# A change to a kernel

A Trainium2 kernel in Tile for eight cores. Each change is traced through the code before it is run; then its result is given, and at the end why.

## The inputs

From the reference program:

~~~python
kernel_name = 'mk_xattn_ffn_d1_seqx_r4_a539ad'
_drawn_inputs = setup_float32
def setup_float32(seed: int=0):
    np.random.seed(seed)
    _w = jnp.asarray
    def _rec_inputs():
        import jax
        import jax.numpy as jnp
        _rk = jax.random.key(0)
        x = 0.0003765 + 1 * jax.random.normal(jax.random.fold_in(_rk, 1), (8, 256, 512), jnp.float32)
        _lenS = 256 - jax.random.randint(jax.random.fold_in(_rk, 7), (8,), 0, max(1, 256 // 4) + 1, jnp.int32)
        _lenS2 = 256 - jax.random.randint(jax.random.fold_in(_rk, 8), (8,), 0, max(1, 256 // 4) + 1, jnp.int32)
        _ctx_2048P = jax.random.normal(jax.random.fold_in(_rk, 11), (8, 16, 512), jnp.float32)
        _ctx_2048c = jax.random.dirichlet(jax.random.fold_in(_rk, 511), 0.3 * jnp.ones((16,), jnp.float32), (8, 256))
        _ctx_2048t = jnp.einsum('bsk,bkd->bsd', _ctx_2048c, _ctx_2048P)
        _ctx_2048t = _ctx_2048t * jax.lax.rsqrt(jnp.mean(jnp.square(_ctx_2048t)) + 1e-12) * 0.953939
        ctx_2048 = -0.000292821 + 1.00034 * (_ctx_2048t + 0.3 * jax.random.normal(jax.random.fold_in(_rk, 611), (8, 256, 512), jnp.float32))
        return (x, ctx_2048)
    x, ctx_2048 = _rec_inputs()
    def _L0_xattn_setup():
        import jax, jax.numpy as jnp
        import numpy as np
        key = jax.random.key(0)
        k1, k2, k3, k4, k5 = jax.random.split(key, 5)
        B, D_MODEL, L = (2, 256, 512)
        HEAD_DIM = 8
        H = D_MODEL // HEAD_DIM
        return {'k': jax.random.normal(k1, (B, D_MODEL, L), dtype=jnp.float32), 'v': jax.random.normal(k2, (B, D_MODEL, L), dtype=jnp.float32), 'q': jax.random.normal(k3, (B, D_MODEL, L), dtype=jnp.float32), 'ssm_kernel': jax.random.normal(k4, (H, L), dtype=jnp.float32), 'D': jax.random.normal(k5, (H,), dtype=jnp.float32), 'head_dim': HEAD_DIM}
    _L0_xattn_all = _L0_xattn_setup()
    _L0_xattn_in = {k: v for k, v in _L0_xattn_all.items() if k in ('ssm_kernel', 'D')}
    del _L0_xattn_all
    def _L0_ffn_setup():
        import jax, jax.numpy as jnp
        import numpy as np
        HIDDEN = 512
        INTER = 2048
        BATCH, LOCAL_SEQ = (2, 1024)
        key = jax.random.key(0)
        k1, k2, k3 = jax.random.split(key, 3)
        h_shard = jax.random.normal(k1, (BATCH, LOCAL_SEQ, HIDDEN), dtype=jnp.float32)
        w_gate_up = jax.random.normal(k2, (2 * INTER, HIDDEN), dtype=jnp.float32) * 0.02
        w_down = jax.random.normal(k3, (HIDDEN, INTER), dtype=jnp.float32) * 0.02
        return {'h_shard': h_shard, 'w_gate_up': w_gate_up, 'w_down': w_down}
    _L0_ffn_all = _L0_ffn_setup()
    _L0_ffn_in = {k: v for k, v in _L0_ffn_all.items() if k in ('w_gate_up', 'w_down')}
    del _L0_ffn_all
    return {'x': x, 'ctx_2048': ctx_2048, 'L0_xattn_ssm_kernel': _L0_xattn_in['ssm_kernel'], 'L0_xattn_D': _L0_xattn_in['D'], 'L0_ffn_w_gate_up': _L0_ffn_in['w_gate_up'], 'L0_ffn_w_down': _L0_ffn_in['w_down']}
def setup_float32(seed=0):
    import zlib
    import numpy as np
    out = dict(_drawn_inputs(seed))
    spreads = {}
    factors = {'L0_ffn_w_gate_up': 8.0, 'L0_ffn_w_down': 8.0}
    for name, (base, spread) in spreads.items():
        noise = np.random.default_rng([zlib.crc32(name.encode()), seed]).standard_normal(out[name].shape)
        drawn = base * np.exp(spread * noise) if base else spread * noise
        out[name] = jnp.asarray(drawn.astype(out[name].dtype))
    for name, factor in factors.items():
        out[name] = (out[name] * factor).astype(out[name].dtype)
    return out
def setup_inputs():
    return {k: jnp.asarray(v).astype(jnp.bfloat16) for k, v in setup_float32(0).items()}
~~~

## The kernel

This version passes the check below.

~~~python
import concourse.bass as bass
from concourse import mybir
from concourse.masks import make_identity
BF16 = mybir.dt.bfloat16
F32 = mybir.dt.float32
ALU = mybir.AluOpType
ACTF = mybir.ActivationFunctionType
EPS = 1e-5
GROUPS = [list(range(8))]
def input_shard_spec():
    ax = ("core_a", "core_b", "hbm")
    return {
        "x": (None, ax, None),
        "ctx_2048": (None, ax, None),
        "L0_xattn_ssm_kernel": (ax, None),
        "L0_xattn_D": (ax,),
        "L0_ffn_w_gate_up": (ax, None),
        "L0_ffn_w_down": (None, ax),
    }
def raw(ap, offset, dims):
    return bass.AP(tensor=ap.tensor, offset=ap.offset + offset, ap=[list(ap.ap[0])] + dims)
def kernel(tc, ins, outs):
    nc = tc.nc
    out = outs[0]
    x = ins["x"][:, :, :].rearrange("(t b) q l -> t q b l", t=2)
    ctx = ins["ctx_2048"][:, :, :].rearrange("(t b) q l -> t q b l", t=2)
    sk, dd = ins["L0_xattn_ssm_kernel"], ins["L0_xattn_D"]
    wgu = ins["L0_ffn_w_gate_up"][:, :].rearrange("(c p) h -> c p h", p=128)
    wd = ins["L0_ffn_w_down"][:, :].rearrange("(c p) i -> p c i", p=128)
    E = mybir.EngineType
    with tc.manual_schedule(engines={E.PE, E.Activation, E.DVE, E.Pool, E.SP}), tc.sbuf_pool(name="sbuf", bufs=1) as sb, tc.psum_pool(name="psum", bufs=1) as ps, \
            tc.tile_pool(name="dram", bufs=1, space=bass.MemoryType.DRAM) as dr:
        def tile(name, shape, dt=BF16, **kw):
            return sb.tile(shape, dt, name=name, **kw)
        def bank(name, shape, dt, tag, bufs):
            return ps.tile(shape, dt, name=name, tag=tag, bufs=bufs)
        ident = tile("ident", [128, 128])
        ctx_sb = [tile(f"ctx{t}", [128, 512]) for t in range(2)]
        x_sb = [tile(f"x{t}", [128, 512]) for t in range(2)]
        wg_sb = [tile(f"wg{c}", [128, 512]) for c in range(4)]
        wd_sb = tile("wd_sb", [128, 4, 256])
        d_bc = tile("d_bc", [128, 4])
        zero = tile("zero", [128, 512])
        pad = dr.tile([4, 256], BF16, name="pad")
        toepA = tile("toepA", [128, 4, 384])
        toep0 = tile("toep0", [128, 4, 128])
        mhalf = tile("mhalf", [128, 1], F32)
        scr = tile("scr", [128, 1])
        z4 = tile("z4", [4, 128])
        nc.vector.memset(z4[:], 0.0)
        nc.vector.memset(zero[:], 0.0)
        nc.scalar.dma_start(out=pad[:, 0:128], in_=z4[:])
        nc.sync.dma_start(out=ctx_sb[0][:], in_=ctx[0])
        nc.sync.dma_start(out=pad[:, 128:256], in_=sk[:, 0:128])
        nc.sync.dma_start(out=x_sb[0][:], in_=x[0])
        ska = sk[:]
        nc.sync.dma_start(out=toepA[:], in_=bass.AP(tensor=ska.tensor, offset=ska.offset + 1,
                                                    ap=[[1, 128], [512, 4], [1, 384]]))
        nc.sync.dma_start(out=wg_sb[0][:], in_=wgu[0])
        pa = pad[:]
        nc.sync.dma_start(out=toep0[:], in_=bass.AP(tensor=pa.tensor, offset=pa.offset + 1,
                                                    ap=[[1, 128], [256, 4], [1, 128]]))
        nc.sync.dma_start(out=ctx_sb[1][:], in_=ctx[1])
        nc.sync.dma_start(out=wg_sb[1][:], in_=wgu[1])
        nc.sync.dma_start(out=x_sb[1][:], in_=x[1])
        for c in range(2, 4):
            nc.sync.dma_start(out=wg_sb[c][:], in_=wgu[c])
        nc.sync.dma_start(out=wd_sb[:], in_=wd)
        nc.scalar.activation(scr[:], zero[:, 0:1], ACTF.Silu)
        make_identity(nc, ident[:])
        nc.gpsimd.memset(mhalf[:], -0.5)
        nc.gpsimd.dma_start(out=d_bc[:], in_=bass.AP(tensor=dd[:].tensor, offset=dd[:].offset, ap=[[0, 128], [1, 4]]))
        wp = bank("wp", [128, 512], F32, "yp", 3)
        for _ in range(6):
            nc.tensor.matmul(wp[:], zero[:, 0:128], zero[:], start=True, stop=True)
        wgT = [tile(f"wgT{c}", [128, 4, 128]) for c in range(4)]
        wdT = tile("wdT", [128, 2, 512])
        wgA = [tile(f"wgA{c}", [128, 8, 512]) for c in range(4)]
        wdA = tile("wdA", [128, 8, 1024])
        cols = [(0, 0, 512), (1, 0, 256), (1, 256, 256)]
        every = [tile(f"every{k}", [128, 8, n]) for k, (_, _, n) in enumerate(cols)]
        fin = [tile(f"fin{k}", [128, n]) for k, (_, _, n) in enumerate(cols)]
        k2 = [tile(f"k2_{t}", [128, 16, 64]) for t in range(2)]
        q2 = [tile(f"q2_{t}", [128, 16, 64]) for t in range(2)]
        kv = [tile(f"kv_{t}", [128, 16, 144]) for t in range(2)]
        x2 = [tile(f"x2_{t}", [128, 512], F32) for t in range(2)]
        xnT = [tile(f"xnT_{t}", [128, 4, 128]) for t in range(2)]
        hT = [tile(f"hT_{t}", [128, 16, 128]) for t in range(2)]
        with tc.collective(replica_groups=GROUPS, sems=8,
                           shared_outs=[a[:] for a in wgA] + [wdA[:]] + [e[:] for e in every]) as cc:
            def broadcast(k, dst, src):
                inc = cc.remote_dma_broadcast_einops(dst, src, remote_sem=cc.sems[k], repeat="R p f -> S p R f")
                cc.wait_inc(cc.sems[k], inc, acquire=[dst])
            def transpose4(src):
                pt = bank("pt", [128, 4, 128], BF16, "mix", 3)
                for b in range(4):
                    nc.tensor.transpose(pt[:, b, :], src(b), ident[:])
                return pt
            def rstd(stats, tag):
                mv = tile(f"mv{tag}", [128, 2], F32)
                ve = tile(f"ve{tag}", [128, 1], F32)
                rs = tile(f"rs{tag}", [128, 1], F32)
                nc.vector.bn_aggr(out=mv[:], in_=stats)
                nc.vector.tensor_scalar(out=ve[:], in0=mv[:, 1:2], scalar1=EPS, scalar2=None, op0=ALU.add)
                nc.gpsimd.tensor_tensor(out=rs[:], in0=ve[:], in1=mhalf[:], op=ALU.pow)
                return mv, rs
            V, A, G = nc.vector, nc.scalar, nc.gpsimd
            S = {}
            def k_rev(t, eng):
                S["cr", t] = tile(f"cr{t}", [128, 4, 128])
                eng.tensor_copy(out=S["cr", t][:], in_=raw(ctx_sb[t][:], 127, [[128, 4], [-1, 128]]))
            def k_tr(t):
                pt = transpose4(lambda b: S["cr", t][:, b, :])
                S["k", t] = pt[:].rearrange("p a (h e) -> p (a h) e", h=4)
            def k_main(t):
                V.tensor_copy(out=k2[t][:, :, 0:32], in_=S["k", t])
            def k_dup(t):
                A.copy(out=k2[t][:, :, 32:48], in_=S["k", t][:, :, 0:16])
            def k_sq(t):
                A.activation(kv[t][:, :, 0:32], k2[t][:, :, 0:32], ACTF.Square)
            def k_mul(t, d, eng):
                n = 32 if d < 4 else 16
                eng.tensor_mul(out=kv[t][:, :, d * 32:d * 32 + n], in0=k2[t][:, :, 0:n], in1=k2[t][:, :, d * 4:d * 4 + n])
            def q_stats(t):
                st = tile(f"sta{t}", [128, 6], F32)
                V.bn_stats(out=st[:], in_=x_sb[t][:])
                S["q", t] = rstd(st[:], f"a{t}")
            def q_norm(t):
                mv, rs = S["q", t]
                S["qn", t] = tile(f"qn{t}", [128, 512])
                V.tensor_scalar(out=S["qn", t][:], in0=x_sb[t][:], scalar1=mv[:, 0:1], scalar2=rs[:],
                                op0=ALU.subtract, op1=ALU.mult)
            def q_tr(t):
                pt = transpose4(lambda b: S["qn", t][:, b * 128:(b + 1) * 128])
                S["qt", t] = pt[:].rearrange("p a (h e) -> p (a h) e", h=4)
            def q_copy(t, half, copy):
                copy(out=q2[t][:, :, half * 32:half * 32 + 32], in_=S["qt", t])
            def w_tr(c):
                S["w", c] = transpose4(lambda b: wg_sb[c][:, b * 128:(b + 1) * 128])
            def w_send(c):
                A.copy(out=wgT[c][:], in_=S["w", c][:])
                broadcast(c, wgA[c][:], wgT[c][:].rearrange("p a b -> p (a b)"))
            def wd_tr(i):
                S["wd", i] = transpose4(lambda b: wd_sb[:, b, i * 128:(i + 1) * 128])
            def wd_copy(i):
                A.copy(out=wdT[:, i], in_=S["wd", i][:].rearrange("p a b -> p (a b)"))
            def wd_send():
                broadcast(4, wdA[:], wdT[:].rearrange("p a b -> p (a b)"))
            def toep_diag():
                dI = tile("dI", [128, 4, 128])
                d3 = raw(d_bc[:], 0, [[1, 4], [0, 128]])
                V.tensor_mul(out=dI[:], in0=raw(ident[:], 127, [[0, 4], [-1, 128]]), in1=d3)
                S["dI"] = dI
            def toep_add():
                V.tensor_add(out=toep0[:], in0=toep0[:], in1=S["dI"][:])
            def conv(t, lb, part):
                if part != 1:
                    S["yp", t, lb] = []
                for hp in range(2):
                    if part != 1:
                        S["yp", t, lb].append(bank("yp", [128, 2, 144], F32, "yp", 3))
                    yp = S["yp", t, lb][hp]
                    for hh in range(2):
                        h = hp * 2 + hh
                        for s in range(lb + 1):
                            if (s == lb and part == 0) or (s < lb and part == 1):
                                continue
                            w = toep0[:, h, :] if s == lb else toepA[:, h, (lb - s - 1) * 128:(lb - s) * 128]
                            nc.tensor.matmul(yp[:, hh, :], w, kv[t][:, s * 4 + h, :], start=(hh == 0 and s == 0), stop=(s == lb),
                                             skip_group_check=True)
            def evac(t, lb):
                ys = tile("ys", [128, 4, 4, 48], tag="ys", bufs=3)
                y4 = tile("y4", [128, 4, 16], tag="y4", bufs=3)
                S["y", t, lb] = ys, y4
                for hp in range(2):
                    yp = S["yp", t, lb][hp]
                    hs = slice(2 * hp, 2 * hp + 2)
                    v = yp[:, :, 0:128].rearrange("p h (d e) -> p h d e", d=4)
                    A.copy(out=ys[:, hs, :, 16:48], in_=v)
                    A.copy(out=ys[:, hs, 1:4, 4:16], in_=v[:, :, 1:4, 20:32])
                    A.copy(out=y4[:, hs, :], in_=yp[:, :, 128:144])
            def prod(t, lb):
                ys, y4 = S["y", t, lb]
                pr = tile("pr", [128, 8, 128], tag="pr", bufs=3)
                S["pr", t, lb] = pr
                q, y, z, p = q2[t][:, lb * 4:lb * 4 + 4, :], ys[:], y4[:], pr[:]
                V.tensor_mul(out=raw(p, 0, [[128, 4], [32, 4], [1, 32]]),
                             in0=raw(q, 32, [[-4, 4], [64, 4], [1, 32]]),
                             in1=raw(y, 16, [[44, 4], [192, 4], [1, 32]]))
                V.tensor_mul(out=raw(p, 640, [[128, 3], [32, 4], [1, 32]]),
                             in0=raw(q, 4, [[4, 3], [64, 4], [1, 32]]),
                             in1=raw(y, 64, [[48, 3], [192, 4], [1, 32]]))
                V.tensor_mul(out=raw(p, 512, [[32, 4], [16, 2], [1, 16]]),
                             in0=raw(q, 16, [[64, 4], [16, 2], [1, 16]]),
                             in1=raw(z, 0, [[16, 4], [0, 2], [1, 16]]))
            def acc_x(t, half):
                S["acc", t, half] = bank("acc", [128, 256], F32, "acc", 2)
                nc.tensor.matmul(S["acc", t, half][:], ident[:], x_sb[t][:, half * 256:(half + 1) * 256],
                                 start=True, stop=False, skip_group_check=True)
            def red(t, lb):
                acc, col = S["acc", t, lb // 2], (lb % 2) * 128
                for m in range(8):
                    nc.tensor.matmul(acc[:, col:col + 128], S["pr", t, lb][:, m, :], ident[:], start=False,
                                     stop=(m == 7), skip_group_check=True)
            def n_stats(t, half):
                if ("st", t) not in S:
                    S["st", t] = tile(f"stb{t}", [128, 2, 6], F32)
                V.bn_stats(out=S["st", t][:, half, :], in_=S["acc", t, half][:])
            def n_rstd(t):
                S["n", t] = rstd(S["st", t][:], f"b{t}")
            def n_norm(t):
                mv, rs = S["n", t]
                nm = tile(f"nm{t}", [128, 1], F32)
                xn = tile(f"xn{t}", [128, 512])
                S["xn", t] = xn
                V.scalar_tensor_tensor(out=nm[:], in0=mv[:, 0:1], scalar=-1.0, in1=rs[:], op0=ALU.mult, op1=ALU.mult)
                A.activation(xn[:, 256:512], S["acc", t, 1][:], ACTF.Identity, bias=nm[:], scale=rs[:])
                V.tensor_scalar(out=xn[:, 0:256], in0=S["acc", t, 0][:], scalar1=mv[:, 0:1], scalar2=rs[:],
                                op0=ALU.subtract, op1=ALU.mult)
            def n_tr(t):
                pt = transpose4(lambda b: S["xn", t][:, b * 128:(b + 1) * 128])
                A.copy(out=xnT[t][:, 0:2], in_=pt[:, 0:2])
                V.tensor_copy(out=xnT[t][:, 2:4], in_=pt[:, 2:4])
            def n_keep(t):
                for half in range(2):
                    A.copy(out=x2[t][:, half * 256:(half + 1) * 256], in_=S["acc", t, half][:])
            def gate_up(t, g):
                c, gp = g // 2, g % 2
                gu = bank("gu", [128, 2, 2, 128], F32, "mix", 3)
                for u in range(2):
                    for j in range(2):
                        for hb in range(4):
                            nc.tensor.matmul(gu[:, u, j, :], wgA[c][:, 2 * gp + j + 4 * u, hb * 128:(hb + 1) * 128],
                                             xnT[t][:, hb, :], start=(hb == 0), stop=(hb == 3))
                sg = tile("sg", [128, 2, 128], tag="sg", bufs=3)
                A.activation(sg[:], gu[:, 0], ACTF.Silu)
                s = c * 4 + gp * 2
                V.tensor_mul(out=hT[t][:, s:s + 2, :], in0=sg[:], in1=gu[:, 1])
            def down(k):
                t, lo, n = cols[k]
                dn = bank("dn", [128, n], F32, "acc", 2)
                for s in range(16):
                    ib = (s % 4) * 4 + s // 4
                    o = (ib % 2) * 512 + lo
                    nc.tensor.matmul(dn[:], hT[t][:, s, :], wdA[:, ib // 2, o:o + n], start=(s == 0), stop=(s == 15))
                V.tensor_add(out=fin[k][:], in0=dn[:], in1=x2[t][:, lo:lo + n])
                broadcast(5 + k, every[k][:], fin[k][:])
                dst = out[t * 4:t * 4 + 4, :, lo:lo + n].rearrange("b (r q) l -> q b r l", r=8)
                nc.sync.dma_start(out=dst, in_=every[k][:])
            k_rev(0, V)
            k_tr(0)
            k_main(0)
            k_dup(0)
            k_sq(0)
            k_mul(0, 4, G)
            q_stats(0)
            k_mul(0, 1, V)
            toep_diag()
            k_mul(0, 2, V)
            k_mul(0, 3, V)
            w_tr(0)
            conv(0, 3, 0)
            q_norm(0)
            w_send(0)
            toep_add()
            q_tr(0)
            conv(0, 3, 1)
            q_copy(0, 0, V.tensor_copy)
            q_copy(0, 1, V.tensor_copy)
            acc_x(0, 1)
            acc_x(0, 0)
            k_rev(1, G)
            evac(0, 3)
            conv(0, 2, 2)
            prod(0, 3)
            evac(0, 2)
            k_tr(1)
            conv(0, 1, 2)
            red(0, 3)
            k_main(1)
            prod(0, 2)
            evac(0, 1)
            conv(0, 0, 2)
            red(0, 2)
            prod(0, 1)
            k_mul(1, 4, G)
            n_stats(0, 1)
            evac(0, 0)
            k_dup(1)
            red(0, 1)
            w_tr(1)
            w_send(1)
            prod(0, 0)
            k_sq(1)
            red(0, 0)
            k_mul(1, 1, V)
            n_stats(0, 0)
            n_rstd(0)
            k_mul(1, 3, G)
            k_mul(1, 2, V)
            q_stats(1)
            n_norm(0)
            w_tr(2)
            n_tr(0)
            n_keep(0)
            w_send(2)
            gate_up(0, 0)
            w_tr(3)
            w_send(3)
            gate_up(0, 1)
            conv(1, 3, 2)
            evac(1, 3)
            q_norm(1)
            q_tr(1)
            q_copy(1, 0, A.copy)
            q_copy(1, 1, A.copy)
            acc_x(1, 1)
            acc_x(1, 0)
            gate_up(0, 2)
            prod(1, 3)
            conv(1, 2, 2)
            evac(1, 2)
            gate_up(0, 3)
            prod(1, 2)
            conv(1, 1, 2)
            evac(1, 1)
            red(1, 3)
            gate_up(0, 4)
            prod(1, 1)
            conv(1, 0, 2)
            evac(1, 0)
            red(1, 2)
            n_stats(1, 1)
            gate_up(0, 5)
            prod(1, 0)
            red(1, 1)
            red(1, 0)
            n_stats(1, 0)
            n_rstd(1)
            wd_tr(0)
            wd_copy(0)
            wd_tr(1)
            wd_copy(1)
            wd_send()
            gate_up(0, 6)
            n_norm(1)
            gate_up(0, 7)
            n_tr(1)
            n_keep(1)
            down(0)
            for g in range(8):
                gate_up(1, g)
            down(1)
            down(2)
~~~

## The check

Each version is built for the chip and then run in the instruction-level simulator with its race detector on. The run must end, and the outputs must be finite and agree with the reference within bounds. A version can fail by a data race, a semaphore race, a deadlock, NaN or inf, wrong values, a read of memory that it has not written, or a refusal by the build. The simulator fills memory that was never written with NaN and refuses most reads of bytes that still belong to an earlier tile. Tile gives a tile its slot at its first write; tiles of one tag take their slots in the order in which the code first writes them, while other ready work may be reordered; a deadlock over slots is found when the kernel is built.

## Change 1, to the kernel above

~~~diff
--- before.py
+++ after.py
@@ -47,32 +47,32 @@
         mhalf = tile("mhalf", [128, 1], F32)
         scr = tile("scr", [128, 1])
         z4 = tile("z4", [4, 128])
-        nc.vector.memset(z4[:], 0.0)
+        nc.gpsimd.memset(z4[:], 0.0)
         nc.vector.memset(zero[:], 0.0)
-        nc.scalar.dma_start(out=pad[:, 0:128], in_=z4[:])
+        ska, pa = sk[:], pad[:]
         nc.sync.dma_start(out=ctx_sb[0][:], in_=ctx[0])
         nc.sync.dma_start(out=pad[:, 128:256], in_=sk[:, 0:128])
         nc.sync.dma_start(out=x_sb[0][:], in_=x[0])
-        ska = sk[:]
+        nc.sync.dma_start(out=wg_sb[0][:], in_=wgu[0])
         nc.sync.dma_start(out=toepA[:], in_=bass.AP(tensor=ska.tensor, offset=ska.offset + 1,
                                                     ap=[[1, 128], [512, 4], [1, 384]]))
-        nc.sync.dma_start(out=wg_sb[0][:], in_=wgu[0])
-        pa = pad[:]
-        nc.sync.dma_start(out=toep0[:], in_=bass.AP(tensor=pa.tensor, offset=pa.offset + 1,
-                                                    ap=[[1, 128], [256, 4], [1, 128]]))
+        nc.gpsimd.dma_start(out=pad[:, 0:128], in_=z4[:])
+        make_identity(nc, ident[:])
+        nc.gpsimd.dma_start(out=d_bc[:], in_=bass.AP(tensor=dd[:].tensor, offset=dd[:].offset, ap=[[0, 128], [1, 4]]))
+        nc.gpsimd.memset(mhalf[:], -0.5)
+        nc.scalar.activation(scr[:], zero[:, 0:1], ACTF.Silu)
+        nc.scalar.dma_start(out=toep0[:], in_=bass.AP(tensor=pa.tensor, offset=pa.offset + 1,
+                                                      ap=[[1, 128], [256, 4], [1, 128]]))
+        nc.sync.dma_start(out=wg_sb[1][:], in_=wgu[1])
         nc.sync.dma_start(out=ctx_sb[1][:], in_=ctx[1])
-        nc.sync.dma_start(out=wg_sb[1][:], in_=wgu[1])
-        nc.sync.dma_start(out=x_sb[1][:], in_=x[1])
         for c in range(2, 4):
             nc.sync.dma_start(out=wg_sb[c][:], in_=wgu[c])
+        nc.sync.dma_start(out=x_sb[1][:], in_=x[1])
         nc.sync.dma_start(out=wd_sb[:], in_=wd)
-        nc.scalar.activation(scr[:], zero[:, 0:1], ACTF.Silu)
-        make_identity(nc, ident[:])
-        nc.gpsimd.memset(mhalf[:], -0.5)
-        nc.gpsimd.dma_start(out=d_bc[:], in_=bass.AP(tensor=dd[:].tensor, offset=dd[:].offset, ap=[[0, 128], [1, 4]]))
         wp = bank("wp", [128, 512], F32, "yp", 3)
-        for _ in range(6):
-            nc.tensor.matmul(wp[:], zero[:, 0:128], zero[:], start=True, stop=True)
+        def warm(n, cols=512):
+            for _ in range(n):
+                nc.tensor.matmul(wp[:, 0:cols], zero[:, 0:128], zero[:, 0:cols], start=True, stop=True)
         wgT = [tile(f"wgT{c}", [128, 4, 128]) for c in range(4)]
         wdT = tile("wdT", [128, 2, 512])
         wgA = [tile(f"wgA{c}", [128, 8, 512]) for c in range(4)]
@@ -137,19 +137,19 @@
                 copy(out=q2[t][:, :, half * 32:half * 32 + 32], in_=S["qt", t])
             def w_tr(c):
                 S["w", c] = transpose4(lambda b: wg_sb[c][:, b * 128:(b + 1) * 128])
-            def w_send(c):
-                A.copy(out=wgT[c][:], in_=S["w", c][:])
+            def w_send(c, copy):
+                copy(out=wgT[c][:], in_=S["w", c][:])
                 broadcast(c, wgA[c][:], wgT[c][:].rearrange("p a b -> p (a b)"))
             def wd_tr(i):
                 S["wd", i] = transpose4(lambda b: wd_sb[:, b, i * 128:(i + 1) * 128])
-            def wd_copy(i):
-                A.copy(out=wdT[:, i], in_=S["wd", i][:].rearrange("p a b -> p (a b)"))
+            def wd_copy(i, copy):
+                copy(out=wdT[:, i], in_=S["wd", i][:].rearrange("p a b -> p (a b)"))
             def wd_send():
                 broadcast(4, wdA[:], wdT[:].rearrange("p a b -> p (a b)"))
             def toep_diag():
                 dI = tile("dI", [128, 4, 128])
                 d3 = raw(d_bc[:], 0, [[1, 4], [0, 128]])
-                V.tensor_mul(out=dI[:], in0=raw(ident[:], 127, [[0, 4], [-1, 128]]), in1=d3)
+                G.tensor_mul(out=dI[:], in0=raw(ident[:], 127, [[0, 4], [-1, 128]]), in1=d3)
                 S["dI"] = dI
             def toep_add():
                 V.tensor_add(out=toep0[:], in0=toep0[:], in1=S["dI"][:])
@@ -169,30 +169,32 @@
                             nc.tensor.matmul(yp[:, hh, :], w, kv[t][:, s * 4 + h, :], start=(hh == 0 and s == 0), stop=(s == lb),
                                              skip_group_check=True)
             def evac(t, lb):
-                ys = tile("ys", [128, 4, 4, 48], tag="ys", bufs=3)
-                y4 = tile("y4", [128, 4, 16], tag="y4", bufs=3)
-                S["y", t, lb] = ys, y4
+                ys = tile("ys", [128, 4, 4, 48], tag="ys", bufs=4)
+                S["y", t, lb] = ys
                 for hp in range(2):
                     yp = S["yp", t, lb][hp]
                     hs = slice(2 * hp, 2 * hp + 2)
                     v = yp[:, :, 0:128].rearrange("p h (d e) -> p h d e", d=4)
                     A.copy(out=ys[:, hs, :, 16:48], in_=v)
                     A.copy(out=ys[:, hs, 1:4, 4:16], in_=v[:, :, 1:4, 20:32])
-                    A.copy(out=y4[:, hs, :], in_=yp[:, :, 128:144])
+            def prod4(t, lb):
+                pr = tile("pr", [128, 8, 128], tag="pr", bufs=5)
+                S["pr", t, lb] = pr
+                q = q2[t][:, lb * 4:lb * 4 + 4, :]
+                for hp in range(2):
+                    V.tensor_mul(out=raw(pr[:], 512 + hp * 64, [[32, 2], [16, 2], [1, 16]]),
+                                 in0=raw(q, hp * 128 + 16, [[64, 2], [16, 2], [1, 16]]),
+                                 in1=raw(S["yp", t, lb][hp][:], 128, [[144, 2], [0, 2], [1, 16]]))
             def prod(t, lb):
-                ys, y4 = S["y", t, lb]
-                pr = tile("pr", [128, 8, 128], tag="pr", bufs=3)
-                S["pr", t, lb] = pr
-                q, y, z, p = q2[t][:, lb * 4:lb * 4 + 4, :], ys[:], y4[:], pr[:]
+                ys = S["y", t, lb]
+                pr = S["pr", t, lb]
+                q, y, p = q2[t][:, lb * 4:lb * 4 + 4, :], ys[:], pr[:]
                 V.tensor_mul(out=raw(p, 0, [[128, 4], [32, 4], [1, 32]]),
                              in0=raw(q, 32, [[-4, 4], [64, 4], [1, 32]]),
                              in1=raw(y, 16, [[44, 4], [192, 4], [1, 32]]))
                 V.tensor_mul(out=raw(p, 640, [[128, 3], [32, 4], [1, 32]]),
                              in0=raw(q, 4, [[4, 3], [64, 4], [1, 32]]),
                              in1=raw(y, 64, [[48, 3], [192, 4], [1, 32]]))
-                V.tensor_mul(out=raw(p, 512, [[32, 4], [16, 2], [1, 16]]),
-                             in0=raw(q, 16, [[64, 4], [16, 2], [1, 16]]),
-                             in1=raw(z, 0, [[16, 4], [0, 2], [1, 16]]))
             def acc_x(t, half):
                 S["acc", t, half] = bank("acc", [128, 256], F32, "acc", 2)
                 nc.tensor.matmul(S["acc", t, half][:], ident[:], x_sb[t][:, half * 256:(half + 1) * 256],
@@ -247,108 +249,120 @@
                 broadcast(5 + k, every[k][:], fin[k][:])
                 dst = out[t * 4:t * 4 + 4, :, lo:lo + n].rearrange("b (r q) l -> q b r l", r=8)
                 nc.sync.dma_start(out=dst, in_=every[k][:])
+            VC, AC, GC = V.tensor_copy, A.copy, G.tensor_copy
+            warm(5)
             k_rev(0, V)
             k_tr(0)
+            q_stats(0)
+            toep_diag()
             k_main(0)
             k_dup(0)
+            warm(4)
+            k_mul(0, 4, G)
             k_sq(0)
-            k_mul(0, 4, G)
-            q_stats(0)
-            k_mul(0, 1, V)
-            toep_diag()
-            k_mul(0, 2, V)
-            k_mul(0, 3, V)
+            for d in (1, 2, 3):
+                k_mul(0, d, V)
             w_tr(0)
+            w_send(0, AC)
             conv(0, 3, 0)
             q_norm(0)
-            w_send(0)
+            w_tr(1)
+            w_send(1, AC)
+            q_tr(0)
             toep_add()
-            q_tr(0)
             conv(0, 3, 1)
-            q_copy(0, 0, V.tensor_copy)
-            q_copy(0, 1, V.tensor_copy)
+            q_copy(0, 0, VC)
+            q_copy(0, 1, VC)
+            k_rev(1, G)
+            w_tr(2)
+            w_send(2, AC)
+            k_tr(1)
+            evac(0, 3)
             acc_x(0, 1)
             acc_x(0, 0)
-            k_rev(1, G)
-            evac(0, 3)
             conv(0, 2, 2)
+            k_main(1)
+            prod4(0, 3)
             prod(0, 3)
             evac(0, 2)
-            k_tr(1)
             conv(0, 1, 2)
-            red(0, 3)
-            k_main(1)
+            k_dup(1)
+            prod4(0, 2)
             prod(0, 2)
             evac(0, 1)
+            red(0, 3)
             conv(0, 0, 2)
+            prod4(0, 1)
+            prod(0, 1)
             red(0, 2)
-            prod(0, 1)
+            evac(0, 0)
+            n_stats(0, 1)
             k_mul(1, 4, G)
-            n_stats(0, 1)
-            evac(0, 0)
-            k_dup(1)
+            w_tr(3)
+            prod4(0, 0)
+            k_sq(1)
+            prod(0, 0)
             red(0, 1)
-            w_tr(1)
-            w_send(1)
-            prod(0, 0)
-            k_sq(1)
+            q_stats(1)
+            k_mul(1, 1, V)
+            k_mul(1, 3, G)
+            k_mul(1, 2, V)
+            q_norm(1)
+            q_tr(1)
             red(0, 0)
-            k_mul(1, 1, V)
             n_stats(0, 0)
             n_rstd(0)
-            k_mul(1, 3, G)
-            k_mul(1, 2, V)
-            q_stats(1)
+            w_send(3, AC)
+            conv(1, 3, 2)
+            q_copy(1, 0, VC)
+            q_copy(1, 1, VC)
             n_norm(0)
-            w_tr(2)
+            evac(1, 3)
             n_tr(0)
+            prod4(1, 3)
             n_keep(0)
-            w_send(2)
+            conv(1, 2, 2)
             gate_up(0, 0)
-            w_tr(3)
-            w_send(3)
-            gate_up(0, 1)
-            conv(1, 3, 2)
-            evac(1, 3)
-            q_norm(1)
-            q_tr(1)
-            q_copy(1, 0, A.copy)
-            q_copy(1, 1, A.copy)
             acc_x(1, 1)
             acc_x(1, 0)
+            evac(1, 2)
+            prod(1, 3)
+            prod4(1, 2)
+            conv(1, 1, 2)
+            gate_up(0, 1)
+            evac(1, 1)
+            prod4(1, 1)
+            prod(1, 2)
+            conv(1, 0, 2)
+            red(1, 3)
+            wd_tr(0)
+            wd_copy(0, AC)
+            prod(1, 1)
             gate_up(0, 2)
-            prod(1, 3)
-            conv(1, 2, 2)
-            evac(1, 2)
-            gate_up(0, 3)
-            prod(1, 2)
-            conv(1, 1, 2)
-            evac(1, 1)
-            red(1, 3)
-            gate_up(0, 4)
-            prod(1, 1)
-            conv(1, 0, 2)
             evac(1, 0)
             red(1, 2)
             n_stats(1, 1)
-            gate_up(0, 5)
+            wd_tr(1)
+            wd_copy(1, AC)
+            wd_send()
+            prod4(1, 0)
             prod(1, 0)
+            gate_up(0, 3)
             red(1, 1)
             red(1, 0)
+            gate_up(0, 4)
             n_stats(1, 0)
             n_rstd(1)
-            wd_tr(0)
-            wd_copy(0)
-            wd_tr(1)
-            wd_copy(1)
-            wd_send()
+            gate_up(0, 5)
+            n_norm(1)
             gate_up(0, 6)
-            n_norm(1)
-            gate_up(0, 7)
             n_tr(1)
             n_keep(1)
+            gate_up(0, 7)
+            for g in range(4):
+                gate_up(1, g)
             down(0)
-            for g in range(8):
+            for g in range(4, 8):
                 gate_up(1, g)
             down(1)
             down(2)
~~~

### Trace

1. The diff by hunk.
 - The z4 memset and the `pad[:, 0:128]` DMA go to the Pool queue. The toep0 load goes to the Activation queue, and the loads of wg, ctx and x are reordered. `warm` writes wp (tag yp).
 - `w_send` and `wd_copy` take a copy function, and `toep_diag` moves to Pool.
 - `evac` loses y4, and ys has 4 slots. The new `prod4` makes slice m=4 of pr from the yp banks on the Vector engine, and pr has 5 slots.
 - The main sequence is reordered, which affects tags yp (3), mix (3), acc (2), ys, pr and sg.

2. Is pad complete before toep0 reads it? Its halves are written by `nc.sync.dma_start(out=pad[:, 128:256], ...)` and `nc.gpsimd.dma_start(out=pad[:, 0:128], in_=z4[:])`. Both stand before the scalar-queue read, so Tile sees two read-after-write edges on the DRAM tile. The Trainium skill says that queues do not order DMAs and that the completion semaphore does, and Tile makes those waits. `pa = pad[:]` is taken before the first write, but it is only an address pattern. The furthest element is 1+127+768+127 = 1023 of 1024. z4 is memset before its DMA, on Pool.

3. Early operands. `zero` is memset on Vector before the Silu and before `warm(5)`. ident, mhalf and d_bc are written on Pool before `q_stats(0)` and `toep_diag`. x_sb[1] arrives later, but `q_stats(1)` and `acc_x(1, *)` wait on it as data. wp is never read.

4. Is `G.tensor_mul` in `toep_diag` legal? All its operands are bf16 in SBUF, and partitions come from dim 0. Its patterns are [0,4],[-1,128] from offset 127 and [1,4],[0,128], which stay inside 128 and 4 elements. No PSUM is touched. `toep_add` precedes `conv(0, 3, 1)`, the first use of toep0 as weights; `conv(0, 3, 0)` skips s == lb.

5. Do the `prod4` indices match the removed multiply? Head h = 2hp+hh.
 - Output: 512+64hp+32hh equals the old 512+32h.
 - q: 128hp+64hh+16 equals 64h+16.
 - y: yp is [128, 2, 144], so offset 128 with step 144 gives columns 128:144 of each head, the columns once copied to y4.
 For hp=1, hh=1, the output is 608..639, which ends slice 4. The other two multiplies in `prod` cover 0..511 and 640..1023. Every `red` therefore reads 1024 written elements, provided that both calls come first.
 They do: prod4/prod for (0,3), (0,2), (0,1), (0,0), (1,3), (1,2), (1,1) and (1,0) each precede the matching red, and each prod4 precedes its prod, so `S["pr", t, lb]` exists.

6. Is `prod4` legal on Vector? It takes one PSUM input (fp32) and one SBUF input, and writes bf16 to SBUF. The skill's PSUM page allows one tensor input from PSUM. Activation reads the same bank in `evac`, and the skill says that read against read also collides. Tile's bank tracker serializes two engines on one bank within a tensor, and evac is traced first, so prod4 waits on it.

7. Accumulation bits. In conv the start flag is on hh=0, s=0 only. For (0,3) part 0 issues it, and part 1 adds s=3 without it; head 1 finds its bits clear. `warm` writes another bank. The acc_x calls start both acc banks before the first red of each t.

8. Is there a slot cycle on yp? A slot is now freed by Vector as well as Activation, and `conv(0, 2, 2)` stands before `prod4(0, 3)`.
 - wp and (0,3)a,b fill three slots. (0,2)a takes wp's after `warm(4)`; (0,2)b needs (0,3)a, hence prod4(0,3).
 - Vector reaches that after the q_copies and `k_main(1)`, which need q_tr(0) and k_tr(1). TensorE issues both before conv(0,2). There is no cycle if each engine keeps its own order.
 - (0,1)b needs prod4(0,2), which waits behind prod(0,3) and evac(0,2); both follow conv(0,2). (0,0)b needs prod4(0,1), behind prod(0,2).
 - (1,3)b needs prod4(0,0). Before it Vector has n_stats(0,1), which needs red(0,2), already issued.
 - (1,2)b needs prod4(1,3). Vector first does n_norm(0) and the n_tr(0) copy, and TensorE issues n_tr(0) before conv(1,2).
 - (1,1)b needs prod4(1,2), behind the gate_up(0,0) multiply and prod(1,3); gate_up(0,0) precedes conv(1,1). (1,0)b needs prod4(1,1), behind the gate_up(0,1) multiply, and that group also precedes conv(1,0).
 Every chain ends earlier on TensorE.

9. The mix tag: k0, w0, w1, q0, w2, k1, w3, q1, n0, gu00, gu01, wd0, gu02, wd1, gu03 and so on.
 - q0 takes k0's slot after k_main and k_dup. w2 and k1 take those of w0 and w1, whose copies precede evac(0,3) on Activation.
 - w3 is held until `w_send(3, AC)`, which follows k_sq(1). q1 and n0 use the other two slots meanwhile. gu00 needs w3 or q1 free, and both copies wait only on earlier TensorE work.
 - gu03 needs wd0 or gu02; `wd_copy(0, AC)` follows evac(1,1) and frees wd0.

10. The other tags.
 - acc_x(1,1) waits for n_keep(0) on Activation, behind evac(1,3), which needs only conv(1,3). down(0) follows n_keep(1), and down(2) reuses down(0)'s bank.
 - The sixth pr, (1,2), needs red(0,3), long issued. ys (1,3) needs prod(0,3).

11. Data order for t=1. The kv parts 4, 0, 1, 3 and 2 are all written before `conv(1, 3, 2)`, and k_dup(1) precedes k_mul 1 to 3. q_tr(1) precedes red(0,0) on TensorE and needs q_norm(1), whose Vector predecessors do not need red(0,0). n_stats(0,0) follows red(0,0). down(0) follows all eight gate_up(0, g) and wd_send.

12. The broadcasts keep the order 0,1,2,3,4,5,6,7, each with its own semaphore and a destination written once. The issuing engine is not printed. Each wait follows its own send, and a peer's send needs no later step here.

13. Space: ys adds 1536 bytes and pr adds 4096, against y4's removal; the large tiles leave ample room. PSUM stays at 3+3+2 = 8 banks.

14. Weighing. The riskiest new access is prod4's read of yp after the next conv has been written in the code. It closes on `V.tensor_mul` in prod4 being an accessor that holds the slot, and on the acyclic order in step 8. What remains is a small chance of a slot deadlock at the build. The forecast is a pass.

Verdict before the run: it passes the check (chance of passing: 79 in 100).

### Result

The version passed the check.

## Why change 1 passed

A near version deadlocked:

~~~text
concourse.bass_interp.DeadlockException: Deadlock detected!
Tile yp_452 (needed by I-453, InstMatmult from kernel.py::169) is waiting for a slot of tag 'yp' (without tag= or offset=, a tile's tag is its name) of pool 'psum' (bufs=3); all of that tag's slots are held by yp_406, yp_415, yp_445.
If the tiles on a line above must be live at the same time, raise bufs= for their tag or give some of them another tag.
Core 0, ins I-454, InstMatmult from kernel.py::169 deadlocked waiting for instruction I-453, InstMatmult from kernel.py::169 to start in instruction I-454
[cut]
~~~

From that version to this one:

~~~diff
--- before.py
+++ after.py
@@ -304,32 +304,33 @@
             prod(0, 0)
             red(0, 1)
+            q_stats(1)
             k_mul(1, 1, V)
             k_mul(1, 3, G)
             k_mul(1, 2, V)
+            q_norm(1)
+            q_tr(1)
             red(0, 0)
             n_stats(0, 0)
             n_rstd(0)
             w_send(3, AC)
-            q_stats(1)
             conv(1, 3, 2)
+            q_copy(1, 0, VC)
+            q_copy(1, 1, VC)
             n_norm(0)
             evac(1, 3)
             n_tr(0)
+            prod4(1, 3)
             n_keep(0)
-            q_norm(1)
             conv(1, 2, 2)
-            q_tr(1)
-            q_copy(1, 0, VC)
-            q_copy(1, 1, VC)
             gate_up(0, 0)
             acc_x(1, 1)
             acc_x(1, 0)
             evac(1, 2)
-            prod4(1, 3)
             prod(1, 3)
+            prod4(1, 2)
             conv(1, 1, 2)
-            prod4(1, 2)
             gate_up(0, 1)
             evac(1, 1)
+            prod4(1, 1)
             prod(1, 2)
             conv(1, 0, 2)
@@ -337,5 +338,4 @@
             wd_tr(0)
             wd_copy(0, AC)
-            prod4(1, 1)
             prod(1, 1)
             gate_up(0, 2)
~~~

The riskiest place is tag `yp`: three slots, two banks per `conv`, and each bank now held until the new `prod4` has read it. The second bank of `conv(1, 2, 2)` takes the slot of the first bank of `conv(1, 3, 2)`, so TensorE can issue it only after `prod4(1, 3)`. That multiply reads `q2[1]`, written by `q_copy(1, 0, VC)` and `q_copy(1, 1, VC)` from `q_tr(1)`, TensorE work. Here `q_norm(1)` and `q_tr(1)` stand before `red(0, 0)`, hence before that conv. `prod4(1, 3)` itself also moved, ahead of `gate_up(0, 0)`, whose Vector multiply no longer stands in front of it. So nothing that frees this slot needs later TensorE work.

The near version issued `conv(1, 2, 2)` first and `q_tr(1)` after it. TensorE waited for a slot, the slot for `prod4(1, 3)`, and that for the transpose behind the waiting matmul. In that version `prod4(1, 3)` also stood on Vector behind the multiply of `gate_up(0, 0)`, whose matmuls come after `conv(1, 2, 2)` too, so moving `q_tr(1)` alone would not have been enough. Its message fits: `yp_452` waits while `yp_406`, `yp_415` and `yp_445` hold all three. The gaps of 9 and 7 suit 8 matmuls per bank for `conv(1, 3, 2)` and 6 for `conv(1, 2, 2)`, each plus one. The names are therefore very likely those banks, with `yp_452` the second of `conv(1, 2, 2)`. The rule comes from the message and the code: a slot's release must not depend on work later in the waiting engine's order. The build found it, so no program existed. Chip behaviour: not run.

The trace in hindsight. The forecast was right. Step 8 decided it by walking the `yp` slots. It is incomplete at the point that mattered: for the second bank of `conv(1, 2, 2)` it names only "n_norm(0) and the n_tr(0) copy" ahead of `prod4(1, 3)`, omitting the two `q_copy` calls and `q_tr(1)`. Step 11 places `q_tr(1)` before `red(0,0)` but does not join it to the slot chain. Recounted and agreeing: 1023 of 1024, 608 to 639, 1536 and 4096 bytes, 8 banks. Step 12 left the issuing engine of the broadcasts open, and the slot chain does not turn on it. The pass settles step 14's doubt about a slot deadlock at the build.

To carry over. When a change makes another reader hold a PSUM slot longer, list all inputs of that reader and all work ahead of it on its own engine, and check that the engine waiting for the slot issues what each of them needs before the wait.
